# A change to a kernel

A Trainium2 kernel in Tile. Each change is traced through the code before it is run; then its result is given, and at the end why.

## The inputs

The reference program's inputs, by name, type and shape:

~~~text
L0_attn_x: float32 [2, 1024, 256]
L0_attn_Wq: float32 [256, 256]
L0_attn_bq: float32 [256]
L0_attn_Wk: float32 [256, 64]
L0_attn_bk: float32 [64]
L0_attn_Wv: float32 [256, 64]
L0_attn_bv: float32 [64]
L0_attn_Wo: float32 [256, 256]
L0_attn_bo: float32 [256]
L0_ffn_w_gate: int8 [256, 1024]
L0_ffn_w_up: int8 [256, 1024]
L0_ffn_w_down: int8 [1024, 256]
L0_ffn_s_gate: float32 [1024]
L0_ffn_s_up: float32 [1024]
L0_ffn_s_down: float32 [256]
L1_attn_Wq: float32 [256, 2048]
L1_attn_Wk: float32 [256, 2048]
L1_attn_Wv: float32 [256, 2048]
L1_attn_Wa: float32 [256, 16]
L1_attn_ba: float32 [16]
L1_attn_Wb: float32 [256, 16]
L1_attn_bb: float32 [16]
L1_attn_Wg: float32 [256, 2048]
L1_attn_Wo: float32 [2048, 256]
L1_attn_conv_q_w: float32 [2048, 1, 4]
L1_attn_conv_q_b: float32 [2048]
L1_attn_conv_k_w: float32 [2048, 1, 4]
L1_attn_conv_k_b: float32 [2048]
L1_attn_conv_v_w: float32 [2048, 1, 4]
L1_attn_conv_v_b: float32 [2048]
L1_attn_ln_w: float32 [128]
L1_attn_ln_b: float32 [128]
L1_ffn_up_weight: float32 [1024, 256]
L1_ffn_down_weight: float32 [256, 1024]
L1_ffn_up_scale: float32 [1024]
L1_ffn_down_scale: float32 [256]
L1_ffn_output_scale: float32 [1]
~~~

## The kernel

This version passes the check below. Parts that the changes do not touch are left out, as marked.

~~~python
from contextlib import ExitStack
from functools import partial
from itertools import chain
import numpy as np
import concourse.bass as bass
import concourse.tile as tile
from concourse import mybir
from concourse._compat import with_exitstack
F32 = mybir.dt.float32
F32R = mybir.dt.float32r
I8 = mybir.dt.int8
I32 = mybir.dt.int32
# ... lines 13 to 15 left out
PSUM = bass.MemoryType.PSUM
P = 128
B, T, E = 2, 1024, 256
NT = B * T // P
# ... lines 20 to 25 left out
H, DK, KS = 16, 128, 4
SCALE = DK ** -0.5
HP = 2
NS = H // HP
HT = 512
HC = HT // P
# ... lines 32 to 34 left out
U = HP * HC
EPS = 1e-5
NEG = -1e30
def constants():
    i, j = np.arange(P)[:, None], np.arange(P)[None, :]
    ident = (i == j).astype(np.float32)
    freqs = (np.float32(10000.0) ** (-(2.0 * np.arange(D // 2, dtype=np.float32)) / D)).astype(np.float32)
    theta = np.arange(1, T + 1, dtype=np.float32)[:, None] * freqs
    cos, sin = np.cos(theta).astype(np.float32), np.sin(theta).astype(np.float32)
    cosT = np.tile(np.concatenate([cos, cos], 1).T, (P // D, 1))
    sinT = np.tile(np.concatenate([-sin, sin], 1).T, (P // D, 1))
    causal = np.where(j <= i, 0.0, NEG).astype(np.float32)
    idl = np.broadcast_to(np.eye(SB, dtype=np.float32), (P, SB, SB))
    ib = np.tile(np.eye(BL, dtype=np.float32), (Q, 1))
    pat = np.zeros((P, G), np.float32)
    for g in range(G):
        pat[ROW * g + 3 * D : ROW * g + 3 * D + 2, g] = 1.0
    return {
# ... lines 53 to 55 left out
        "c_ident": ident,
        "c_rope": np.stack([cosT, sinT], axis=1),
        "c_mask": np.stack([ident, causal.T], axis=1),
    }
LEAD, SETTLE = 1.7, 0.28
SPLIT = 0.75
NEXT = 3
DELAY = 7
FSTEP = 3
GBUFS = 3
AHEAD = 4
# ... lines 67 to 75 stand in the diff
    def link(self, made):
        if self.strict and self.last is not None:
            self.tc.add_manual_dep(
                made.ins, self.last.ins.name,
                mybir.DependencyInfo(mybir.DependencyClass.NoSync, mybir.DependencyReason.DATA), reason="order",
            )
        self.last = made
        self.count += 1
        return made
def delta_rule(
    tc, a, w1d, xs, ident, load_tokens, store_tokens, mm3, sub_low, rsqrt, layernorm, open_pool, gx, gates, halves,
    before, out, up_scale, down_scale, te,
):
# ... lines 89 to 91 left out
    early = open_pool(left, "dearly", "left", 2)
    conv_pool = open_pool(left, "dconv", "left")
    x2 = open_pool(cols, "dx", "left", 2)
    pools = {}
    dram = left.enter_context(tc.tile_pool(name="ddram", bufs=2, space=bass.MemoryType.DRAM))
    ps_p = open_pool(left, "ps_p", "left", 2, PSUM)
    ps_m = open_pool(left, "ps_m", "left", 2, PSUM)
    def open_late():
        pools["late"] = open_pool(right, "dlate", "right", 2)
        pools["w"] = open_pool(outer, "dw", "right")
        for name, bufs in (("c", 2), ("t", 1), ("l", 1)):
            pools[name] = open_pool(right, "ps_" + name, "right", bufs, PSUM)
# ... lines 104 to 107 left out
    def half_tile(pool, tag, bufs):
        return pool.tile([P, HT], F32, name=tag, tag=tag, bufs=bufs)
    def bank(pool, tag, name):
        return pool.tile([P, HT], F32, name=name, tag=tag)
    def q4(t):
        return t.rearrange("p (c t) -> p c t", t=P)
    cw = load(a["conv_w"], [P, 3, H, KS], "cw")
    cb = load(a["conv_b"], [P, 3, H], "cb")
    lnw = load(a["ln_w"], [P, 1], "lnw")
    lnb = load(a["ln_b"], [P, 1], "lnb")
    nc.vector.tensor_scalar(lnw, lnw, -0.5, None, ALU.mult)
    nc.vector.tensor_scalar(lnb, lnb, 0.5, None, ALU.mult)
    X = cst.tile([3 * BL, 2 * U, 2 * BL], F32, name="X", tag="X")
    nc.gpsimd.memset(X, 0.0)
    lo = cst.tile([P, 2 * U, BL], F32, name="lo", tag="lo")
    dt = cst.tile([P, 2 * U, BL], F32, name="dt", tag="dt")
# ... lines 124 to 126 left out
    halos = cst.tile([P, 3, H, KS - 1], F32, name="halos", tag="halos")
    ends = cst.tile([P, 3, H, KS - 1], F32, name="ends", tag="ends")
    def decay(hi, hd, which, tag):
        t = half_tile(early if tag == "da" else pools["w"], tag, 2)
        nc.sync.dma_start(out=t, in_=halves[hi]["dec"][which, hd].partition_broadcast(P))
        return t
    def weights(m, s):
        w = []
        for part in range(2):
            pool, name = pools["w"] if m == "g" else x2, f"w{m}{part}"
            t = pool.tile([P, 2, HP * P], F32R, name=name, tag=name, bufs=2 if m == "k" else 1)
            nc.sync.dma_start(
                out=t.bitcast(F32),
                in_=w1d[m, part][:, s * HP * P : (s + 1) * HP * P].rearrange("(k p) f -> p k f", p=P),
            )
# ... lines 142 to 148 stand in the diff
    def project(m, i, h):
        hi, s = place(i)
        if h == 0 and ("w" + m) not in st[i]:
            st[i]["w" + m] = weights(m, s)
        wh, wl = st[i]["w" + m]
        xh, xl = halves[hi]["xh"], halves[hi]["xl"]
        pp = bank(ps_p, "p", "pp")
        hs = slice(h * P, (h + 1) * P)
        for k in range(2):
            mm3(pp, wh[:, k, hs], wl[:, k, hs], xh[:, k, :], xl[:, k, :], k == 0, k == 1)
        return pp
    def carry(n):
        nc.gpsimd.memset(ends[:, n], 0.0)
        for d in range(1, KS):
            part = early.tile([P, H, KS - 1], F32, name="part", tag="tmp")
            w = cw[:, n, :, KS - 1 - d : KS - d].to_broadcast([P, H, d])
            nc.gpsimd.tensor_mul(part[:, :, 0:d], halos[:, n, :, KS - 1 - d :], w)
            nc.gpsimd.tensor_add(ends[:, n, :, 0:d], ends[:, n, :, 0:d], part[:, :, 0:d])
    def conv(m, i, h, bufs, pp):
# ... lines 168 to 212 stand in the diff
                te.link(nc.tensor.matmul(pkk[:, t], lhsT=k[:, t], rhs=k[:, t], start=True, stop=True))
            nc.vector.scalar_tensor_tensor(
# ... lines 215 to 221 stand in the diff
        else:
            st[i]["d1"] = st[i - 1]["d1"]
        for q in range(Q):
            r = slice(q * BL, (q + 1) * BL)
            nc.sync.dma_start(
                out=st[i]["d1"][q, n * U : (n + 1) * U].rearrange("u j t -> j u t"), in_=lt[r, :, r]
            )
    def split_block(i):
        t = early.tile([P, 2 * SB * SB], F32, name="ll", tag="ll", bufs=1)
        b = lambda n: t[:, n * SB * SB : (n + 1) * SB * SB].rearrange("p (j t) -> p j t", t=SB)
        return b(0), b(1), t
    def blocks(i, psum):
        NB = Q * 2 * U
        ll, tt, dd = split_block(i)
        d1 = st[i]["d1"]
        for h in range(2):
            r = slice(h * SB, (h + 1) * SB)
            nc.sync.dma_start(
                out=ll[h * NB : (h + 1) * NB], in_=d1.rearrange("q u j t -> (q u) j t")[:, r, r]
            )
        nc.sync.dma_start(out=tt.rearrange("p c r -> p (c r)"), in_=a["c_idl"])
        for q in range(Q):
# ... lines 244 to 249 stand in the diff
            n, m = j + 1, SB - 1 - j
            tmp = early.tile([P, 64], F32, name="tmp", tag="tmp")
            tm = tmp[:, 0 : n * m].rearrange("p (c r) -> p c r", r=m)
            nc.vector.tensor_mul(
# ... lines 254 to 260 stand in the diff
            out=d2_.rearrange("h q u c r -> (h q u) (c r)"), in_=tt.rearrange("p c r -> p (c r)")
        )
        for q in range(Q):
            for h in range(2):
                o = q * BL + h * SB
                nc.sync.dma_start(
                    out=dt[o : o + SB, :, h * SB : (h + 1) * SB], in_=d2_[h, q].rearrange("u c r -> c u r")
                )
# ... lines 269 to 275 stand in the diff
        with tc.high_priority():
# ... lines 277 to 300 stand in the diff
        p1 = bank(*psum, "p1").rearrange("p (u t) -> p u t", t=BL)
        with tc.high_priority():
# ... lines 303 to 389 stand in the diff
        for c in chunks:
            for h in range(HP):
                n = (c - c1) * HP + h
                oc, r1 = o[:, c, h, :], rs[:, n : n + 1]
                how = (NORM if i < last else NORM_LAST)[n]
                if how == "A":
                    nc.scalar.activation(oc, oc, AF.Identity, bias=nb[:, n : n + 1], scale=r1)
# ... lines 397 to 405 stand in the diff
            y = half_tile(pools["late"], "y", 1)[:, 0 : nc_ * P]
            nc.scalar.activation(pt, pt, AF.Identity, bias=lnb, scale=lnw)
            nc.vector.scalar_tensor_tensor(y, st[i]["gt", h][:, t1], 1.0, pt, ALU.add, ALU.mult)
            yh = pools["late"].tile([P, HT], F32R, name="yh", tag="yh", bufs=2)[:, 0 : nc_ * P]
            yl = pools["late"].tile([P, HT], F32R, name="yl", tag="yl", bufs=2)[:, 0 : nc_ * P]
# ... lines 411 to 418 stand in the diff
                    t = slice((c0 + c) * P, (c0 + c + 1) * P)
                    yh, yl = ys[h]
                    mm3(pf[:, c, :], yh[:, t], yl[:, t], wo[0][:, h, :], wo[1][:, h, :], h == 0, h == HP - 1)
            xc = x[:, c1 + c0 : c1 + c0 + 2, :]
            nc.vector.tensor_add(xc, pf, xc)
# ... lines 424 to 448 stand in the diff
            for h in range(HP):
                r = slice(h * P, (h + 1) * P)
                te.link(nc.tensor.matmul(
                    pr[:, r], lhsT=st[i]["v", h][:, t], rhs=ident, start=True, stop=(M is None), is_transpose=True
                ))
# ... lines 454 to 468 stand in the diff
                keep = dict(tag="S", bufs=NS) if c == HC - 1 else dict(tag="M")
                Mn = pools["late"].tile([P, HP * P], F32, name="M", **keep)
                for h in range(HP):
                    r = slice(h * P, (h + 1) * P)
# ... lines 473 to 484 stand in the diff
                if M is not None:
                    te.link(nc.tensor.matmul(po[:, r], lhsT=st[i]["q", h][:, t], rhs=M[:, r], start=True, stop=False))
                te.link(nc.tensor.matmul(
                    po[:, r], lhsT=st[i]["at", h][:, t], rhs=wc[:, r], start=(M is None), stop=True
# ... lines 489 to 505 stand in the diff
        for n in range(4):
            k, c = n // 2, n % 2 * HT
# ... lines 508 to 529 stand in the diff
            if hi == ends:
                x = halves[hi]["x"]
            else:
                x = ring("x2l", [P, HC, E], F32, gx)
                nc.sync.dma_start(
                    out=x, in_=xs[hi * HT : (hi + 1) * HT, :].rearrange("(n p) e -> p n e", p=P)
                )
            for n in range(0, nc_, 2):
                if hi == ends:
                    while not halves[hi].get("done", 0) > c0 + n:
                        yield 0.5
                pt = bank(ps_p, "p", "pt").rearrange("p (k t) -> p k t", k=2)
                for k in range(2):
                    for i in range(2):
                        te.link(nc.tensor.transpose(
                            pt[:, k, i * P : (i + 1) * P], x[:, c0 + n + i, k * P : (k + 1) * P], ident
                        ))
                t = slice(n * P, (n + 2) * P)
                nc.scalar.copy(xh[:, :, t], pt)
                for k in range(2):
                    sub_low(nc.vector, xl[k][:, t], pt[:, k, :], xh[:, k, t])
                yield 0.5
            po = [bank(pools["l"], "l", "po")[:, w_], bank(ps_m, "m", "po")[:, w_]]
            for f in range(NF + 1):
                if f < NF:
                    ph = bank(ps_p, "p", "ph")[:, w_]
                    for k in range(2):
# ... lines 557 to 563 stand in the diff
                    yield 0.86 * nc_ / HC
                if f > 0:
                    g = f - 1
# ... lines 567 to 573 stand in the diff
            for d in range(2):
                nc.scalar.activation(ys[d][:, w_], po[d], AF.Copy, scale=down_scale[:, d : d + 1])
            for n in range(0, nc_, 2):
                pt = bank(ps_p, "p", "pt").rearrange("p (c e) -> p c e", e=E)
                for i in range(2):
                    for d in range(2):
                        t = slice((n + i) * P, (n + i + 1) * P)
                        te.link(nc.tensor.transpose(pt[:, i, d * P : (d + 1) * P], ys[d][:, t], ident))
                xc = x[:, c0 + n : c0 + n + 2, :]
                nc.vector.tensor_add(xc, pt, xc)
# ... lines 584 to 653 stand in the diff
def tile_two_layers(ctx: ExitStack, tc: tile.TileContext, a, out):
    nc = tc.nc
    te = InLine(tc)
    const = ctx.enter_context(tc.tile_pool(name="const", bufs=1))
    drams = ctx.enter_context(tc.tile_pool(name="drams", bufs=1, space=bass.MemoryType.DRAM))
    xs = drams.tile([B * T, E], F32, name="xs", tag="xs")
    def load(pool, src, shape, dtype=F32, name=None, eng=None):
        t = pool.tile(shape, dtype, name=name, tag=name)
        (eng or nc.sync).dma_start(out=t, in_=src)
# ... lines 663 to 669 left out
    ident = load(const, a["c_ident"], [P, P], name="ident")
    def load_tokens(pool, n, count, bufs=1, tag="xtok"):
        t = pool.tile([P, count, E], F32, name="xtok", tag=tag, bufs=bufs)
        nc.sync.dma_start(out=t, in_=xs[n * P : (n + count) * P, :].rearrange("(n p) e -> p n e", p=P))
        return t
    def store_tokens(dst, n, t):
        nc.sync.dma_start(out=dst[n * P : (n + t.shape[1]) * P, :].rearrange("(n p) e -> p n e", p=P), in_=t)
    def rsqrt(y, var, v, t, eps=EPS, eng=None):
        nc.vector.tensor_scalar(v, var, eps, None, ALU.add)
        nc.vector.tensor_scalar(t.bitcast(I32), v.bitcast(I32), 1, None, ALU.logical_shift_right)
        nc.vector.tensor_scalar(y.bitcast(I32), t.bitcast(I32), -1, 0x5F3759DF, ALU.mult, ALU.add)
        for _ in range(3):
            if eng is None:
                nc.vector.tensor_mul(t, y, y)
                nc.vector.scalar_tensor_tensor(t, t, -0.5, v, ALU.mult, ALU.mult)
                nc.vector.scalar_tensor_tensor(y, t, 1.5, y, ALU.add, ALU.mult)
            else:
                eng.tensor_mul(t, y, y)
                eng.tensor_mul(t, t, v)
                eng.tensor_scalar(t, t, -0.5, 1.5, ALU.mult, ALU.add)
                eng.tensor_mul(y, y, t)
    def layernorm(pool, x, t0, n, tag="ln"):
        m = pool.tile([P, n, 11], F32, name=tag, tag=tag)
        for i in range(n):
            nc.vector.bn_stats(m[:, i, 5:11], x[:, t0 + i, :])
            nc.vector.bn_aggr(m[:, i, 0:2], m[:, i, 5:11])
        rsqrt(m[:, :, 2], m[:, :, 1], m[:, :, 3], m[:, :, 4])
        for i in range(n):
            nc.vector.tensor_scalar(
                x[:, t0 + i, :], x[:, t0 + i, :], m[:, i, 0:1], m[:, i, 2:3], ALU.subtract, ALU.mult
            )
    def transpose_split(psum, tag, x, hi, lo, n, col):
        pt = psum.tile([P, 2, 2 * P], F32, name="pt", tag=tag)
        for k in range(2):
            for i in range(2):
                te.link(nc.tensor.transpose(pt[:, k, i * P : (i + 1) * P], x[:, n + i, k * P : (k + 1) * P], ident))
        nc.scalar.copy(hi[:, :, col : col + 2 * P], pt)
        sub_low(nc.vector, lo[:, :, col : col + 2 * P], pt, hi[:, :, col : col + 2 * P])
    def mm3(out, lhi, llo, rhi, rlo, k0=True, k1=True):
        te.link(nc.tensor.matmul(out, lhsT=lhi, rhs=rhi, start=k0, stop=False))
        te.link(nc.tensor.matmul(out, lhsT=lhi, rhs=rlo, start=False, stop=False))
        te.link(nc.tensor.matmul(out, lhsT=llo, rhs=rhi, start=False, stop=k1))
# ... lines 712 to 717 left out
    w1d = {}
    def split_weights(pool):
        for m in "kqvgo":
            for part in range(2):
                shape = [H * P, E] if m == "o" else [E, H * P]
                w1d[m, part] = drams.tile(shape, F32, name=f"w1{m}{part}", tag=f"w1{m}{part}")
# ... lines 724 to 746 left out
    def open_pool(group, name, side, bufs=1, space=bass.MemoryType.SB):
        return group.enter_context(tc.tile_pool(name=name, bufs=bufs, side=side, space=space))
    halves = [dict() for _ in range(2 * B)]
    def gates(hi, raw, psum):
# ... lines 751 to 754 left out
        ge = hv["ge"] = gx.tile([P, H, HC], F32, name="ge", tag="ge")
        dec = hv["dec"] = drams.tile([2, H, HT], F32, name=f"dec{hi}", tag=f"dec{hi}")
        bank = lambda name: psum[0].tile([P, HT], F32, name=name, tag=psum[1])
# ... lines 758 to 772 left out
        nc.scalar.activation(ab, pab, AF.Sigmoid, bias=bab)
# ... lines 774 to 787 left out
        dg = raw()[0:H, 0 : H * HC].rearrange("h (g c) -> h g c", c=HC)
# ... lines 789 to 793 left out
        te.link(nc.tensor.matmul(pe, lhsT=ones, rhs=dg.rearrange("h g c -> h (g c)"), start=True, stop=True))
# ... lines 795 to 878 left out
    def project(b, m, half, xs):
        xh, xl = xs
        c0, nr = m * P, (P, P, 64)[m]
        c = slice(half * 512, half * 512 + 512)
        tt = []
        pp = ps_s.tile([P, 2, 512], F32, name="pp", tag="s")
        for r in range(2):
            w0 = c0 + r * 320
            for k in range(2):
                n = P if r else nr
                mm3(pp[0:n, r, :], whi[:, k, w0 : w0 + n], wlo[:, k, w0 : w0 + n],
                    xh[:, k, :], xl[:, k, :], k == 0, k == 1)
            t = work.tile([P, 512], F32, name="t", tag="t", bufs=4)
            nc.vector.scalar_tensor_tensor(
                t[0:nr], pp[0:nr, r, :], bqk[0:nr, 2 * m + r : 2 * m + r + 1], rope[0:nr, r, c], ALU.add, ALU.mult
            )
            tt.append(t)
        if m == 2:
            if half == 0:
                pool, tag, bufs = (work2, "es", 4) if b == 0 else (work, "xf", 1)
                vts[b] = pool.tile([P, 2, 512], F32, name="vt", tag=tag, bufs=bufs)
            nc.scalar.activation(vts[b][:, half, :], pp[:, 1, :], AF.Identity, bias=bqk[:, 5:6])
        t = tt[0]
        eng = nc.vector if b == 0 and m != 1 else nc.gpsimd
        eng.tensor_add(t[0:nr], t[0:nr], tt[1][0:nr])
        hi = work.tile([P, 512], F32R, name="hi", tag="hi")
        lo = work.tile([P, 512], F32R, name="lo", tag="lo")
        nc.scalar.copy(hi[0:nr], t[0:nr])
        sub_low(eng, lo[0:nr], t[0:nr], hi[0:nr])
        hf, lf = hi.bitcast(F32), lo.bitcast(F32)
        if m < 2:
            for s, src in enumerate((hf, hf, lf)):
                nc.sync.dma_start(
                    out=qds[b][m][:, :, s * D : s * D + D, c].rearrange("k g r t -> (k g) r t"), in_=src
                )
        else:
            for s, src in enumerate((hf, lf, hf)):
                nc.sync.dma_start(out=kds[b][:, s * D : s * D + D, c], in_=src[0:64, :])
# ... lines 917 to 928 left out
        for c0 in range(0, T, T // nh):
# ... lines 930 to 1050 left out
    def layer_out(b, ih):
        for n in range(4 * ih, 4 * ih + 4):
            po = ps_e.tile([P, E], F32, name="po", tag="e")
            for k in range(2):
                te.link(nc.tensor.matmul(
                    po, lhsT=yTs[b, k][:, n * P : (n + 1) * P], rhs=wout["w"][:, k, :], start=(k == 0), stop=(k == 1)
# ... lines 1057 to 1060 left out
    def first_pass():
        for b in range(B):
# ... lines 1063 to 1069 left out
            for kv in range(HKV):
# ... lines 1071 to 1078 left out
                if b + 1 < B and kv >= NEXT:
# ... lines 1080 to 1082 left out
                    if n < 2:
                        if half == 0:
                            clear_rows(b + 1, n)
                        xs = xcols[b + 1][half]
# ... lines 1087 to 1095 left out
    def second_pass():
        late = []
# ... lines 1098 to 1114 left out
    def open_ffn(group):
        wfp = open_pool(group, "wffn", "right")
        tiles = []
# ... lines 1118 to 1130 left out
        def new(tag, shape, bufs, dtype=F32):
            return pool.tile(shape, dtype, name=tag, tag=tag, bufs=bufs)
        def block(n):
# ... lines 1134 to 1137 left out
            hs = []
            po = [ps_o.tile([P, E], F32, name="po", tag="o") for _ in range(2)]
            for f in range(NF + 2):
                if f < NF:
# ... lines 1142 to 1150 left out
                    h, hh, hl = (
# ... lines 1152 to 1182 left out
        def run(blocks):
            for n in blocks:
                yield from block(n)
        gpool = open_pool(gate_group, "graw", "right", GBUFS)
        def gate0():
            return gates(0, lambda t=F32: gpool.tile([P, HT], t, name="graw", tag="graw"), (ps_h, "h"))
# ... lines 1189 to 1222 left out
    for _ in part0:
# ... lines 1224 to 1226 left out
    def rest():
        yield from ffn0(range(TB, NT, 2))
        ffn_group.close()
        l0.close()
# ... lines 1231 to 1293 left out
~~~

## The check

Each version is built for the chip and then run in the instruction-level simulator with its race detector on. The run must end, and the outputs must be finite and agree with the reference within bounds. A version can fail by a data race, a semaphore race, a deadlock, NaN or inf, wrong values, a read of memory that it has not written, or a refusal by the build. The simulator fills memory that was never written with NaN and refuses most reads of bytes that still belong to an earlier tile. Tile gives a tile its slot at its first write; tiles of one tag take their slots in the order in which the code first writes them, while other ready work may be reordered; a deadlock over slots is found when the kernel is built.

## Change 1, to the kernel above

~~~diff
--- before.py
+++ after.py
@@ -67,9 +67,38 @@
 START = 29
 RAW = 4
 NORM, NORM_LAST = 'PDAPDAPD', 'DDADADAA'
-KEYS, OTHERS, FIRST_OTHERS, RECUR, RESTS, GATES, LEVELS, TAIL = 4.8, 10.8, 15.2, 9.6, 4.4, 3.1, 24.2, 1.7
-FFN0, FFN1, FFN1_LAST, FFN1_TAIL = 15.0, 2.0, 8.0, 1.0
-LEVEL_STEPS = 7.0, 1.5, 1.5, 3.0, 1.7, 2.7, 0.509, 2.908
+UNIT, GAP = 120, 10
+AT_ROWS, AT_QUERIES, AT_KC, AT_GATE, AT_SCORES = 1, 31, (42, 52), 61, (71, 81)
+AT_KEYS, AT_DECAY, AT_TRIANGLE = 91, 113, (131, 141, 146)
+AT_BLOCKS, BLOCK_STEP = (44, 52), 3.5
+AT_LEVELS = 43, 53, 73, 83, 103, 113, 132, 142
+AT_FFN = 24
+AT_FINISH, AT_HALF = (41, 51, 101, 111), (10, 20, 40, 40)
+FFN0, FFN1, FFN1_LAST, FFN1_TAIL = 7.6, 22.0, 27.0, 40.0
+class Places:
+    def __init__(self, te):
+        self.te, self.streams, self.count, self.held = te, [], 0, 0
+    def add(self, gen, at, base=None, share=None, chain=False):
+        self.count += 1
+        self.streams.append([at, self.count, gen, at if base is None else base, share, chain])
+    def run(self, end, idle=()):
+        while True:
+            due = sorted(p for p in self.streams if p[0] < end)
+            if not due:
+                return
+            p = due[0]
+            if p[5] and self.te.count < self.held + 4:
+                p = next((o for o in due if o[4]), p)
+            before = self.te.count
+            w = next(p[2], None)
+            if w is None:
+                self.streams.remove(p)
+            elif p[4]:
+                p[0] += w * UNIT / p[4]
+            else:
+                p[0] = max(p[0], p[3] + w)
+            if p[5] and self.te.count > before:
+                self.held = self.te.count
 class InLine:
     def __init__(self, tc):
         self.tc, self.strict, self.last, self.count = tc, False, None, 0
@@ -142,7 +171,7 @@
             w.append(t)
         return w
     st = [dict() for _ in range(B * 2 * NS)]
-    tails, state = [], [None] * NS
+    state, lines = [None] * NS, Places(te)
     last = B * 2 * NS - 1
     def place(i):
         return divmod(i, NS)
@@ -168,45 +197,48 @@
         hi, s = place(i)
         n, hd = "qkv".index(m), s * HP + h
         acc = half_tile(early if m == "k" else conv_pool, m, bufs)
-        nc.scalar.activation(
-            acc, pp, AF.Identity, bias=cb[:, n, hd : hd + 1], scale=cw[:, n, hd, KS - 1 : KS]
-        )
-        if hi % 2 == 0:
-            nc.scalar.copy(halos[:, n, hd, :], pp[:, HT - KS + 1 :])
-        for d in range(1, KS):
-            nc.vector.scalar_tensor_tensor(
-                acc[:, d:], pp[:, 0 : HT - d], cw[:, n, hd, KS - 1 - d : KS - d], acc[:, d:], ALU.mult, ALU.add
-            )
+        with tc.high_priority():
+            nc.scalar.activation(
+                acc, pp, AF.Identity, bias=cb[:, n, hd : hd + 1], scale=cw[:, n, hd, KS - 1 : KS]
+            )
+            if hi % 2 == 0:
+                nc.scalar.copy(halos[:, n, hd, :], pp[:, HT - KS + 1 :])
+            for d in range(1, KS):
+                nc.vector.scalar_tensor_tensor(
+                    acc[:, d:], pp[:, 0 : HT - d], cw[:, n, hd, KS - 1 - d : KS - d], acc[:, d:], ALU.mult, ALU.add
+                )
         if hi % 2:
             if s == 0 and h == 0:
                 carry(n)
             nc.vector.tensor_add(acc[:, 0 : KS - 1], acc[:, 0 : KS - 1], ends[:, n, hd, :])
         nc.scalar.activation(acc, acc, AF.Silu)
         st[i][m, h] = acc
-    def keys(i):
+    def keys(i, t0):
         hi, s = place(i)
         col = halves[hi]["col"]
-        lt = early.tile([P, U, P], F32, name="lt", tag="lt", bufs=5)
-        st[i]["lt"] = lt
-        nc.gpsimd.memset(lt[:, :, 0:1], 0.0)
-        dec = [decay(hi, s * HP + h, 0, "da") for h in range(HP)]
         pps = [project("k", i, h) for h in range(HP)]
         if i < last:
             st[i + 1]["wk"] = weights("k", place(i + 1)[1])
         for h in range(HP):
             conv("k", i, h, 10, pps[h])
-        yield 1.3 * HP
+        yield t0 + AT_DECAY - AT_KEYS
+        lt = early.tile([P, U, P], F32, name="lt", tag="lt", bufs=5)
+        st[i]["lt"] = lt
+        nc.gpsimd.memset(lt[:, :, 0:1], 0.0)
         for h in range(HP):
             hd = s * HP + h
+            dec = decay(hi, hd, 0, "da")
             d1 = early.tile([P, HC, P], F32, name="d1", tag="raw", bufs=RAW)
             nc.gpsimd.affine_select(
                 d1, col[:, :, hd].unsqueeze(2).to_broadcast([P, HC, P]),
                 pattern=[[0, HC], [1, P]], compare_op=ALU.is_equal, fill=0.0, base=0, channel_multiplier=-1,
             )
             e = half_tile(early, "at", 10)
-            nc.vector.tensor_tensor_scan(e, dec[h], d1.rearrange("p c t -> p (c t)"), 0.0, ALU.mult, ALU.add)
+            nc.vector.tensor_tensor_scan(e, dec, d1.rearrange("p c t -> p (c t)"), 0.0, ALU.mult, ALU.add)
             st[i]["at", h] = e
-            k = st[i]["k", h]
+        for h in range(HP):
+            yield t0 + AT_TRIANGLE[h] - AT_KEYS
+            e, k = st[i]["at", h], st[i]["k", h]
             pkk = bank(ps_m, "m", "pkk")
             for c in range(HC):
                 t = slice(c * P, (c + 1) * P)
@@ -215,7 +247,7 @@
                 lt[:, h * HC : (h + 1) * HC, 1:P], q4(pkk)[:, :, 1:P], SCALE, q4(e)[:, :, 0 : P - 1],
                 ALU.mult, ALU.mult,
             )
-            yield 1.1
+        yield t0 + AT_TRIANGLE[2] - AT_KEYS
         n = i % 2
         if n == 0:
             st[i]["d1"] = dram.tile([Q, 2 * U, BL, BL], F32, name="d1_", tag="d1_")
@@ -244,6 +276,7 @@
             nc.sync.dma_start(
                 out=lo[q * BL : q * BL + SB, :, SB:BL], in_=d1[q, :, 0:SB, SB:BL].rearrange("u j t -> j u t")
             )
+        yield AT_BLOCKS[1]
         wide = bank(*psum, "pi")[:, 0 : SB * SB].rearrange("p (c r) -> p c r", r=SB)
         nc.scalar.copy(wide, tt)
         for j in range(SB - 1):
@@ -254,7 +287,7 @@
                 tm, wide[:, 0:n, j : j + 1].to_broadcast([P, n, m]), ll[:, j : j + 1, j + 1 : SB].to_broadcast([P, n, m])
             )
             nc.vector.tensor_sub(wide[:, 0:n, j + 1 : SB], wide[:, 0:n, j + 1 : SB], tm)
-            yield 0.3
+            yield AT_BLOCKS[1] + BLOCK_STEP * (j + 1)
         nc.scalar.copy(tt, wide)
         d2_ = dram.tile([2, Q, 2 * U, SB, SB], F32, name="d2_", tag="d2_")
         nc.sync.dma_start(
@@ -269,7 +302,6 @@
         nc.vector.transpose(dd, dt.rearrange("p u t -> p (u t)"))
         st[i]["dd"] = dd.rearrange("p (u t) -> p u t", t=BL)
     def levels(i, psum):
-        yield LEVEL_STEPS[0]
         dd = st[i]["dd"]
         quarter = [slice(q * BL, (q + 1) * BL) for q in range(Q)]
         p0 = bank(*psum, "p0").rearrange("p (u t) -> p u t", t=BL)
@@ -277,24 +309,23 @@
             for v in range(2 * U):
                 for r in quarter:
                     te.link(nc.tensor.matmul(p0[r, v, :], lhsT=lo[r, v, :], rhs=dd[r, v, :], start=True, stop=True))
-        yield LEVEL_STEPS[1]
         n0 = early.tile([P, 2 * U, BL], F32, name="n0", tag="tt", bufs=1)
         nc.vector.scalar_tensor_tensor(
             n0, p0, -1.0, ib.unsqueeze(1).to_broadcast([P, 2 * U, BL]), ALU.mult, ALU.add
         )
+        yield AT_LEVELS[1]
         px = bank(*psum, "px").rearrange("p (u t) -> p u t", t=BL)
         with tc.high_priority():
             for v in range(2 * U):
                 for r in quarter:
                     te.link(nc.tensor.matmul(px[r, v, :], lhsT=dt[r, v, :], rhs=n0[r, v, :], start=True, stop=True))
-        yield LEVEL_STEPS[2]
         nc.scalar.copy(X[0 : 3 * BL, :, 0:BL], px[0 : 3 * BL])
         nc.scalar.copy(X[quarter[1], :, BL : 2 * BL], px[quarter[1]])
         nc.vector.transpose(dd.rearrange("p u t -> p (u t)"), px.rearrange("p u t -> p (u t)"))
         for n in range(2):
             for r in quarter:
                 nc.scalar.copy(st[i + n]["lt"][r, :, r], dd[r, n * U : (n + 1) * U])
-        yield LEVEL_STEPS[3]
+        yield AT_LEVELS[2]
         b0, b1, b2, b3 = [slice(q * BL, (q + 1) * BL) for q in range(Q)]
         A, Z = slice(0, 64), slice(64, 128)
         us = [(n * U + u, st[i + n]["lt"], u) for n in range(2) for u in range(U)]
@@ -303,87 +334,109 @@
             for v, lt, u in us:
                 te.link(nc.tensor.matmul(p1[b1, v, :], lhsT=lt[b0, u, b1], rhs=X[b0, v, 0:BL], start=True, stop=True))
                 te.link(nc.tensor.matmul(p1[b3, v, :], lhsT=lt[b2, u, b3], rhs=X[b2, v, 0:BL], start=True, stop=True))
-        yield LEVEL_STEPS[4]
         n1 = early.tile([P, 2 * U, BL], F32, name="n1", tag="tt", bufs=1)
         for r in (b1, b3):
             nc.scalar.activation(n1[r], p1[r], AF.Copy, scale=-1.0)
+        yield AT_LEVELS[3]
         p2 = bank(*psum, "p2").rearrange("p (u t) -> p u t", t=BL)
         with tc.high_priority():
             for v, lt, u in us:
                 te.link(nc.tensor.matmul(p2[b0, v, :], lhsT=n1[b1, v, :], rhs=lt[b1, u, b1], start=True, stop=True))
                 te.link(nc.tensor.matmul(p2[b1, v, :], lhsT=lt[b1, u, b1], rhs=n1[b1, v, :], start=True, stop=True))
                 te.link(nc.tensor.matmul(p2[b2, v, :], lhsT=n1[b3, v, :], rhs=lt[b3, u, b3], start=True, stop=True))
-        yield LEVEL_STEPS[5]
         nc.vector.tensor_copy(X[b1, :, 0:BL], p2[b1])
         for n in range(2):
             lt = st[i + n]["lt"]
             nc.scalar.copy(lt[b0, :, b1], p2[b0, n * U : (n + 1) * U])
             nc.scalar.copy(lt[b2, :, b3], p2[b2, n * U : (n + 1) * U])
         for n in range(2):
+            yield AT_LEVELS[4 + 2 * n]
             p3 = bank(*psum, "p3").rearrange("p (u t) -> p u t", t=64)
             with tc.high_priority():
                 for v, lt, u in us[n * U : (n + 1) * U]:
                     te.link(nc.tensor.matmul(p3[Z, u, :], lhsT=lt[A, u, Z], rhs=X[A, v, :], start=True, stop=True))
-            yield LEVEL_STEPS[6]
             n3 = early.tile([P, U, 64], F32, name="n3", tag="n3", bufs=1)
             nc.scalar.activation(n3[Z], p3[Z], AF.Copy, scale=-1.0)
+            yield AT_LEVELS[5 + 2 * n]
             p4 = bank(*psum, "p4").rearrange("p (u t) -> p u t", t=64)
             with tc.high_priority():
                 for v, lt, u in us[n * U : (n + 1) * U]:
                     te.link(nc.tensor.matmul(p4[A, u, :], lhsT=n3[Z, u, :], rhs=lt[Z, u, Z], start=True, stop=True))
             nc.scalar.copy(st[i + n]["lt"][A, :, Z], p4[A])
-            yield LEVEL_STEPS[7]
-    def others(i):
-        for m in "qv":
-            pps = [project(m, i, h) for h in range(HP)]
-            for h in range(HP):
-                conv(m, i, h, 4, pps[h])
-            yield 1.3 * HP
+    def pair(m, i):
+        pps = [project(m, i, h) for h in range(HP)]
         for h in range(HP):
-            e, k, q = st[i]["at", h], st[i]["k", h], st[i]["q", h]
-            pk = bank(ps_m, "m", "pk")
-            for c in range(HC):
-                t = slice(c * P, (c + 1) * P)
-                te.link(nc.tensor.transpose(pk[:, t], k[:, t], ident))
-            kc = conv_pool.tile([P, HC, P], F32, name="kc", tag="kc", bufs=4)
-            nc.vector.scalar_tensor_tensor(
-                kc, q4(pk), -SCALE, q4(e)[:, :, P - 1 : P].to_broadcast([P, HC, P]), ALU.mult, ALU.mult
-            )
-            st[i]["kc", h] = kc
-            pkq = bank(ps_m, "m", "pkq")
-            for c in range(HC):
-                t = slice(c * P, (c + 1) * P)
-                te.link(nc.tensor.matmul(pkq[:, t], lhsT=k[:, t], rhs=q[:, t], start=True, stop=True))
-            nc.vector.scalar_tensor_tensor(e, pkq, -SCALE, e, ALU.mult, ALU.mult)
-            yield 1.3
-    def rest_of(i):
+            conv(m, i, h, 4, pps[h])
+    def key_rows(i, h):
+        k, e = st[i]["k", h], st[i]["at", h]
+        pk = bank(ps_m, "m", "pk")
+        for c in range(HC):
+            t = slice(c * P, (c + 1) * P)
+            te.link(nc.tensor.transpose(pk[:, t], k[:, t], ident))
+        kc = conv_pool.tile([P, HC, P], F32, name="kc", tag="kc", bufs=4)
+        nc.vector.scalar_tensor_tensor(
+            kc, q4(pk), -SCALE, q4(e)[:, :, P - 1 : P].to_broadcast([P, HC, P]), ALU.mult, ALU.mult
+        )
+        st[i]["kc", h] = kc
+    def scores(i, h):
+        e, k, q = st[i]["at", h], st[i]["k", h], st[i]["q", h]
+        pkq = bank(ps_m, "m", "pkq")
+        for c in range(HC):
+            t = slice(c * P, (c + 1) * P)
+            te.link(nc.tensor.matmul(pkq[:, t], lhsT=k[:, t], rhs=q[:, t], start=True, stop=True))
+        nc.vector.scalar_tensor_tensor(e, pkq, -SCALE, e, ALU.mult, ALU.mult)
+    def decays(i):
         hi, s = place(i)
-        dec = [decay(hi, s * HP + h, 1, "dg") for h in range(HP)]
-        for h in range(HP):
-            q, k = st[i]["q", h], st[i]["k", h]
-            gs = dec[h]
-            nc.gpsimd.tensor_mul(q, q, gs)
-            nc.gpsimd.tensor_mul(q4(k)[:, :, 1:P], q4(k)[:, :, 1:P], q4(gs)[:, :, 0 : P - 1])
-            yield 0.2
+        st[i]["dg"] = [decay(hi, s * HP + h, 1, "dg") for h in range(HP)]
+    def decayed(i, h):
+        q, k, gs = st[i]["q", h], st[i]["k", h], st[i]["dg"][h]
+        nc.gpsimd.tensor_mul(q4(k)[:, :, 1:P], q4(k)[:, :, 1:P], q4(gs)[:, :, 0 : P - 1])
+        nc.gpsimd.tensor_mul(q, q, gs)
+    def gate(i):
         pps = [project("g", i, h) for h in range(HP)]
         for h in range(HP):
             g = half_tile(pools["late"], "gt", 5)
             nc.scalar.activation(g, pps[h], AF.Tanh, scale=0.5)
             st[i]["gt", h] = g
-        yield 1.3 * HP
-    def finish(i, wo, o, chunks):
+    def others(i):
+        pair("v", i)
+        yield AT_QUERIES
+        pair("q", i)
+        for h in range(HP):
+            yield AT_KC[h]
+            key_rows(i, h)
+        if i > 0:
+            yield AT_GATE
+            decays(i)
+            gate(i)
+        for h in range(HP):
+            yield AT_SCORES[h]
+            scores(i, h)
+            if i > 0:
+                decayed(i, h)
+    def rest_of_first():
+        decays(0)
+        for h in range(HP):
+            decayed(0, h)
+        yield AT_GATE
+        gate(0)
+    def finish(i, o, m, chunks, places):
         hi, s = place(i)
         if s == 0:
             halves[hi]["x"] = load_tokens(pools["late"], hi * HC, HC)
         x = halves[hi]["x"]
+        if chunks[0] == 0:
+            st[i]["wo"] = []
+            for part in range(2):
+                t = pools["late"].tile([P, HP, E], F32R, name=f"wo{part}", tag=f"wo{part}", bufs=1)
+                nc.sync.dma_start(
+                    out=t.bitcast(F32),
+                    in_=w1d["o", part][s * HP * P : (s + 1) * HP * P, :].rearrange("(h p) e -> p h e", p=P),
+                )
+                st[i]["wo"].append(t)
+        wo = st[i]["wo"]
         c1, nc_ = chunks[0], len(chunks)
         t1 = slice(c1 * P, (c1 + nc_) * P)
-        m = pools["late"].tile([P, HC * HP, 6], F32, name="om", tag="om")[:, 0 : nc_ * HP, :]
-        for c in chunks:
-            for h in range(HP):
-                st6 = pools["late"].tile([P, 6], F32, name="ost", tag="ost")
-                nc.vector.bn_stats(st6, o[:, c, h, :])
-                nc.vector.bn_aggr(m[:, (c - c1) * HP + h, 0:2], st6)
         rs, nb = m[:, :, 2], m[:, :, 3]
         rsqrt(rs, m[:, :, 1], m[:, :, 4], m[:, :, 5], EPS * SCALE * SCALE, nc.gpsimd if i < last else None)
         nc.vector.scalar_tensor_tensor(nb, m[:, :, 0], -1.0, rs, ALU.mult, ALU.mult)
@@ -397,9 +450,9 @@
                 else:
                     eng = nc.gpsimd if how == "P" else nc.vector
                     eng.tensor_scalar(oc, oc, m[:, n, 0:1], r1, ALU.subtract, ALU.mult)
-        yield 0
         ys = []
         for h in range(HP):
+            yield places[h]
             pt = bank(pools["t"], "t", "pt")[:, 0 : nc_ * P]
             for c in chunks:
                 te.link(nc.tensor.transpose(pt[:, (c - c1) * P : (c - c1 + 1) * P], o[:, c, h, :], ident))
@@ -411,8 +464,8 @@
             (nc.gpsimd.tensor_copy if i < last else nc.scalar.copy)(yh, y)
             sub_low(nc.gpsimd if i < last else nc.vector, yl, y, yh)
             ys.append((yh, yl))
-            yield 0.45 * nc_ / HC
         for c0 in range(0, nc_, 2):
+            yield places[2 + c0 // 2]
             pf = bank(pools["t"], "t", "pf").rearrange("p (c e) -> p c e", e=E)
             for c in range(2):
                 for h in range(HP):
@@ -424,25 +477,27 @@
             if s == NS - 1:
                 layernorm(gx, x, c1 + c0, 2)
                 halves[hi]["done"] = c1 + c0 + 2
-            yield 1.74
-        if s == NS - 1:
-            if hi < 2 * B - 1:
-                store_tokens(xs, hi * HC, x)
-            yield 0
+        if s == NS - 1 and hi < 2 * B - 1:
+            store_tokens(xs, hi * HC, x)
     def recur(i):
         hi, s = place(i)
         ge = halves[hi]["ge"]
         M = state[s] if hi % 2 else None
-        wo = []
-        for part in range(2):
-            t = pools["late"].tile([P, HP, E], F32R, name=f"wo{part}", tag=f"wo{part}", bufs=1)
-            nc.sync.dma_start(
-                out=t.bitcast(F32),
-                in_=w1d["o", part][s * HP * P : (s + 1) * HP * P, :].rearrange("(h p) e -> p h e", p=P),
-            )
-            wo.append(t)
         lt = st[i]["lt"]
         o = pools["late"].tile([P, HC, HP, P], F32, name="o", tag="o")
+        m = pools["late"].tile([P, HC * HP, 6], F32, name="om", tag="om")
+        def moments(c):
+            for h in range(HP):
+                st6 = pools["late"].tile([P, 6], F32, name="ost", tag="ost")
+                nc.vector.bn_stats(st6, o[:, c, h, :])
+                nc.vector.bn_aggr(m[:, c * HP + h, 0:2], st6)
+            part = HC // 2 if i == last else HC
+            if c % part == part - 1:
+                chunks = range(c + 1 - part, c + 1)
+                at = i * UNIT + 3 * GAP * (c + 1) + 3
+                lines.add(finish(
+                    i, o, m[:, chunks[0] * HP : (c + 1) * HP, :], chunks, AT_HALF if i == last else AT_FINISH
+                ), at, at if i == last else (i + 1) * UNIT)
         for c in range(HC):
             t = slice(c * P, (c + 1) * P)
             pr = bank(pools["c"], "c", "pr")
@@ -454,15 +509,20 @@
                 if M is not None:
                     te.link(nc.tensor.matmul(pr[:, r], lhsT=st[i]["k", h][:, t], rhs=M[:, r], start=False, stop=True))
             prs = pools["late"].tile([P, HP * P], F32, name="prs", tag="prs")
-            nc.scalar.copy(prs, pr[:, 0 : HP * P])
-            yield 0.9
+            with tc.high_priority():
+                nc.scalar.copy(prs, pr[:, 0 : HP * P])
+            if c:
+                yield 3 * GAP * c + 2
+                moments(c - 1)
+            yield 3 * GAP * c + GAP
             pw = bank(pools["c"], "c", "pw")
             for h in range(HP):
                 r = slice(h * P, (h + 1) * P)
                 te.link(nc.tensor.matmul(pw[:, r], lhsT=lt[:, h * HC + c, :], rhs=prs[:, r], start=True, stop=True))
             wc = pools["late"].tile([P, HP * P], F32, name="wc", tag="wc")
-            nc.scalar.copy(wc, pw[:, 0 : HP * P])
-            yield 0.9
+            with tc.high_priority():
+                nc.scalar.copy(wc, pw[:, 0 : HP * P])
+            yield 3 * GAP * c + 2 * GAP
             Mn = None
             if hi % 2 == 0 or c < HC - 1:
                 pm = bank(pools["c"], "c", "pm")
@@ -473,12 +533,13 @@
                     te.link(nc.tensor.matmul(pm[:, r], lhsT=st[i]["kc", h][:, c, :], rhs=wc[:, r], start=True, stop=True))
                 for h in range(HP):
                     r = slice(h * P, (h + 1) * P)
-                    if M is None:
-                        nc.vector.tensor_copy(Mn[:, r], pm[:, r])
-                    else:
-                        nc.vector.scalar_tensor_tensor(
-                            Mn[:, r], M[:, r], ge[:, s * HP + h, c : c + 1], pm[:, r], ALU.mult, ALU.add
-                        )
+                    with tc.high_priority():
+                        if M is None:
+                            nc.vector.tensor_copy(Mn[:, r], pm[:, r])
+                        else:
+                            nc.vector.scalar_tensor_tensor(
+                                Mn[:, r], M[:, r], ge[:, s * HP + h, c : c + 1], pm[:, r], ALU.mult, ALU.add
+                            )
             po = bank(pools["c"], "c", "po")
             for h in range(HP):
                 r = slice(h * P, (h + 1) * P)
@@ -489,17 +550,14 @@
                 ))
             nc.scalar.copy(o[:, c, :, :].rearrange("p h t -> p (h t)"), po[:, 0 : HP * P])
             M = Mn
-            if i == last and c in (HC // 2 - 1, HC - 1):
-                tails.append(finish(i, wo, o, range(c + 1 - HC // 2, c + 1)))
-            yield 0.6
+            yield 3 * GAP * (c + 1) + (2 if c == HC - 1 else 0)
         state[s] = M
-        if i < last:
-            tails.append(finish(i, wo, o, range(HC)))
+        moments(HC - 1)
     def raws(dtype=F32):
         return early.tile([P, KS - 1 + HT], dtype, name="raw", tag="raw", bufs=RAW)[:, 0:HT]
     def last_ffn():
         def ring(tag, shape, dtype=F32R, pool=early):
-            bufs = {"k": 10, "at": 10, "lt": 5, "ll": 1, "tt": 1, "wq0": 1, "wq1": 1, "wv0": 1, "wv1": 1}.get(tag, 2)
+            bufs = {"k": 10, "at": 10, "lt": 5}.get(tag, 2)
             return pool.tile(shape, dtype, name="s" + tag, tag=tag, bufs=bufs)
         up = [ring("k", [P, HT]) for _ in range(4)]
         dn = [ring("at", [P, 2, E]) for _ in range(4)]
@@ -508,22 +566,25 @@
             raw = raws()
             nc.sync.dma_start(out=raw, in_=a["up"][k * P : (k + 1) * P, c : c + HT])
             nc.scalar.activation(up[n], raw, AF.Sign)
-            yield 0
             raw = raws().rearrange("p (k e) -> p k e", e=E)
             nc.sync.dma_start(
                 out=raw, in_=a["dn"][2 * n * P : (2 * n + 2) * P, :].rearrange("(k p) e -> p k e", p=P)
             )
             nc.scalar.activation(dn[n], raw, AF.Sign)
-            yield 0
-        parts = [ring("lt", [P, 2, HT]) for _ in range(3)]
-        hs = [ring(tag, [P, HT], F32) for tag in ("ll", "tt")]
-        places = []
-        for tags in (("wk0", "wk0", "wk1", "wk1"), ("wq0", "wq1", "wv0", "wv1")):
-            t = [ring(tag, [P, HT], F32R if n < 2 else F32, x2) for n, tag in enumerate(tags)]
-            places.append((t[:2], t[2:]))
+        yield 0
+        parts = [[t[:, n] for n in range(2)] for t in (ring("lt", [P, 2, HT]) for _ in range(2))]
+        parts.append([raws(F32R) for _ in range(2)])
+        hs = [ring("da", [P, HT], F32) for _ in range(2)]
+        places = [(
+            [ring("wk0", [P, HT], F32R, x2) for _ in range(2)], [ring("wk1", [P, HT], F32, x2) for _ in range(2)]
+        )]
         ends = 2 * B - 1
         pieces = [(hi, 0, HC) for hi in range(ends)] + [(ends, c, HC // 2) for c in range(0, HC, HC // 2)]
         for j, (hi, c0, nc_) in enumerate(pieces):
+            if j == 1:
+                places.append((
+                    [ring("k", [P, HT]) for _ in range(2)], [ring("at", [P, HT], F32) for _ in range(2)]
+                ))
             xl, ys = places[j % 2]
             xh = ring("x2h", [P, 2, HT], F32R, gx)
             w_ = slice(0, nc_ * P)
@@ -557,7 +618,7 @@
                         w = up[2 * k + f // 4][:, f % 4 * P : (f % 4 + 1) * P]
                         te.link(nc.tensor.matmul(ph, lhsT=w, rhs=xh[:, k, w_], start=(k == 0), stop=False))
                         te.link(nc.tensor.matmul(ph, lhsT=w, rhs=xl[k][:, w_], start=False, stop=(k == 1)))
-                    h, (hh, hl) = hs[f % 2][:, w_], [parts[f % 3][:, i, w_] for i in range(2)]
+                    h, (hh, hl) = hs[f % 2][:, w_], [parts[f % 3][i][:, w_] for i in range(2)]
                     nc.scalar.activation(h, ph, AF.Relu, scale=up_scale[:, f : f + 1])
                     nc.vector.tensor_copy(hh, h)
                     sub_low(nc.vector if f % 2 == 0 else nc.gpsimd, hl, h, hh)
@@ -567,7 +628,7 @@
                     for d in range(2):
                         for i in range(2):
                             te.link(nc.tensor.matmul(
-                                po[d], lhsT=dn[g // 2][:, g % 2, d * P : (d + 1) * P], rhs=parts[g % 3][:, i, w_],
+                                po[d], lhsT=dn[g // 2][:, g % 2, d * P : (d + 1) * P], rhs=parts[g % 3][i][:, w_],
                                 start=(g == 0 and i == 0), stop=(g == NF - 1 and i == 1),
                             ))
                     yield 0.86 * nc_ / HC
@@ -584,70 +645,53 @@
                 layernorm(gx, x, c0 + n, 2, "lf")
                 store_tokens(out, hi * HC + c0 + n, xc)
                 yield 0.5
-    def rest():
-        while tails:
-            w = next(tails[0], None)
-            if w is None:
-                tails.pop(0)
-            else:
-                yield w
-    def merge(parts, aside=None, chain=None):
-        parts = [[g, w, 0.0, True] for g, w in parts]
-        if aside:
-            parts.append([*aside, 0.0, False])
-        held = None
-        if chain:
-            chain = [*chain, 0.0, True]
-            parts.append(chain)
-        while any(p[3] for p in parts):
-            free = [p for p in parts if not (p is chain and held is not None and te.count < held + 4)]
-            p = min(free or parts, key=lambda p: p[2] / p[1])
-            w = next(p[0], None)
-            if w is None:
-                parts.remove(p)
-            else:
-                p[2] += w
-            if p is chain:
-                held = te.count
     def drain(g):
         for _ in g:
             pass
     for i in range(-AHEAD, last + 1):
         te.strict = i >= 0
+        t = i * UNIT
         if i == -2:
             drain(blocks(0, (ps_m, "m")))
             drain(before)
         if i == -1:
-            merge([(keys(3), KEYS)])
+            drain(keys(3, 0))
             drain(levels(0, (ps_m, "m")))
             open_late()
-        n = i + AHEAD - 1
-        parts = []
-        if n % 2 == 1 and 3 <= n <= last:
-            drain(blocks(n - 1, (pools["l"], "l")))
-        if n % 2 == 0 and 4 <= n <= last + 1:
-            parts.append((levels(n - 2, (pools["l"], "l")), LEVELS))
-        if i != -1 and i + AHEAD <= last:
-            parts.append((keys(i + AHEAD), KEYS))
+        if i < -1:
+            lines.add(keys(i + AHEAD, 0), t)
+        elif i >= 0 and i + AHEAD <= last:
+            lines.add(keys(i + AHEAD, AT_KEYS), t + AT_KEYS, t)
         if i == -2:
-            parts.append((others(0), FIRST_OTHERS))
-        elif 0 <= i + 1 <= last:
-            parts.append((rest_of(0) if i == -1 else chain(others(i + 1), rest_of(i + 1)), OTHERS))
-        if i >= 0 and tails:
-            parts.append((rest(), RESTS))
+            lines.add(others(0), t)
+        elif i == -1:
+            lines.add(rest_of_first(), t)
+        elif 0 <= i < last:
+            lines.add(others(i + 1), t + AT_ROWS, t)
+        if i >= 0:
+            lines.add(recur(i), t, chain=True)
+            if i % 2 == 0 and i + 2 <= last:
+                lines.add(blocks(i + 2, (pools["l"], "l")), t + AT_BLOCKS[0], t)
+            if i % 2 == 1 and i + 1 <= last:
+                lines.add(levels(i + 1, (pools["l"], "l")), t + AT_LEVELS[0], t)
         hi, s = place(i + AHEAD + 1)
         if s == 0 and 0 < hi < 2 * B:
-            parts.append((gates(hi, raws, (ps_m, "m")), GATES))
+            lines.add(gates(hi, raws, (ps_m, "m")), t, share=3.1)
+        if i == -AHEAD:
+            lines.add(before, t, share=FFN0)
         if i == START:
             ffn1 = last_ffn()
-        aside = None
-        if i < -1:
-            aside = before, FFN0
-        elif i >= START:
-            aside = ffn1, FFN1_LAST if i == last else FFN1
-        merge(parts, aside, (recur(i), RECUR) if i >= 0 else None)
-    merge([(rest(), TAIL)], (ffn1, FFN1_TAIL))
-    drain(ffn1)
+            next(ffn1)
+        if i == START + 1:
+            lines.add(ffn1, t + AT_FFN, share=FFN1)
+        for p in lines.streams:
+            if i == last and p[4] == FFN1:
+                p[4] = FFN1_LAST
+        lines.run(t + UNIT)
+    for p in lines.streams:
+        if p[4]:
+            p[4] = FFN1_TAIL
+    lines.run(np.inf)
     for g in (outer, right, cols, left):
         g.close()
 @with_exitstack
~~~

### Trace

**Step 1. The hunks in order.**
- Constants: weights go; places come in (`UNIT`, `AT_*`), with a class `Places` that runs the generator with the smallest position.
- `conv`: same operations, under `high_priority`.
- `keys`: "lt" and "da" are written later, with absolute yields.
- `blocks`, `levels`: yields only.
- `others`, `rest_of`: split into `pair`, `key_rows`, `scores`, `decays`, `decayed`, `gate`.
- `finish`: loads `wo0`/`wo1` (`bufs=1`) itself, takes `m` from `recur`, and yields `places[...]`.
- `recur`: `moments(c)` writes "om" and adds `finish` to `lines`.
- `last_ffn`: rings move to "raw", "da", "k", "at".
- The driver: `merge` is replaced by `lines.run(t + UNIT)`.

**Step 2. How does `Places` order streams?** `due = sorted(p for p in self.streams if p[0] < end)` takes the least position. A yield `w` without a share sets `p[0] = max(p[0], p[3] + w)`, that is, base + w. The chain exception only substitutes a stream with a share; it moves no unshared position. The unique `count` settles ties before generators are compared. So the positions fix the code order.

**Step 3. The start.** `keys(0)`, `keys(1)` run at i = -4, -3 with yields 22, 40, 50, 55, all inside 120. At i = -2 `drain(blocks(0, ...))` finds `st[0]["d1"]`, filled by both. `drain(before)` leaves an exhausted generator in `lines`; `next(p[2], None)` gives None and it is removed. `others(0)` ends at 81, before `rest_of_first` at i = -1. Nothing is missing there.

**Step 4. Do `blocks` and `levels` run after their data?** For even i, `blocks(i+2)` starts at t+44. `keys(i+3)` was added at i-1 and ends at place 146, which is t+26. `levels(i+1)` at odd i finishes the first `lt` at 113, before `recur(i+1)` reads it at 130. The second is written at 142, that is 22 into the next unit, ahead of `recur(i+2)`. The order holds.

**Step 5. `recur` and `moments`.** Yields for c=0 are 10, 20, 30; for c=1 they are 32, 40, 50, 60; for c=3 the end is 122. `moments(c-1)` comes at 32, 62, 92, and `moments(3)` at 122. Each reads `o[:, c]`, written by `nc.scalar.copy(o[:, c, :, :]...)` in the trip before. `m` has 8 rows; the slice for both halves of `last` is rows 0:4 and 4:8, and `finish` indexes from `c - c1`. The indices agree.

**Step 6. `wo` in the middle of the run.** For i < last, `finish(i)` is added at `i*120 + 123` with base `(i+1)*120`. Relative to that base it loads `wo` at 3, transposes at 41 and 51, and runs its `pf` matmuls at 101 and 111. The next load is at 123. One slot of `wo0` is enough here: all readers precede the next writer.

**Step 7. `wo` at the last i.** Take T = 31*120. `finish(30)` has base T: load at T+3, transposes T+41 and T+51, `pf` for c0=0 at T+101, `pf` for c0=2 at T+111. In `recur(31)`, `part = HC // 2` = 2, so `moments(1)`, run at T+62, adds a first `finish(31, ...)` at `31*120 + 3*10*2 + 3` = T+63, base also T+63, with `AT_HALF = (10, 20, 40, 40)`. It runs at T+63 (load of `wo`), T+73, T+83, and its `pf` at T+103.
The code order is therefore: `pf` of 30 (first), `pf` of 31, `pf` of 30 (second).

**Step 8. Can the single `wo` slot bear that order?** The first `finish(31)` has `chunks[0] == 0`, so it writes a new `wo0` with `bufs=1`. That first write needs the slot of `wo0` of 30, whose release depends on all its accessors, among them the `mm3(...)` at T+111. The matmul at T+103 reads the new `wo[0][:, h, :]`, so it needs that DMA. All of `mm3` goes through `te.link`, and `te.strict = i >= 0` is true at 31: each PE instruction gets a dependency on the previous one. So the matmul at T+111 comes after the matmul at T+103. The cycle is:
- `pf` of 31 at T+103 waits for the load of `wo` of 31;
- that load waits for the release of `wo` of 30;
- the release waits for `pf` of 30 at T+111;
- that one is linked behind `pf` of 31.

**Step 9. Could another order of the streams avoid it?** `finish(30)` cannot be ahead of T+111: its last yield is `places[3]` = 111 from base T, and `max` never lowers a position. `finish(31)` cannot be late: no chain or share applies to it, and T+103 sorts before T+111. The adding stream `recur(31)` can be passed over by the count rule, but only while a shared stream is due; it keeps the smallest position and is retried, since later unshared streams are not chosen past it. The interleaving is fixed.

**Step 10. `yh` and `yl` have the same cycle.** Both have `bufs=2`. `finish(30)` fills both slots at 41 and 51 and reads them until T+111. `finish(31)` writes new ones at T+73 and T+83, which wait for T+111, while its own matmul at T+103 reads them. This is a second closed loop, independent of `wo`.

**Step 11. The old driver.** Its `tails` list was drained strictly from `tails[0]`, so one `finish` ended before the next began. The new `lines` drops that rule, and nothing printed replaces it.

**Step 12. `last_ffn`.** "k" and "at" have 10 slots each. Four new tiles of each at i=29 take those of 27 and 28; the later pair takes those of 29, whose readers in `recur(29)` stand earlier. "raw" has four slots and `parts` keeps two; the last `keys` is at i=27 and the last `gates` at i=19. "da" has no later user. The pools close as before.

**Step 13. Weighing.** The data and index checks close. The interleaved `finish(30)` and `finish(31)` form a slot cycle against the PE's linked order on every schedule, and a slot deadlock is found when the kernel is built, before any value is computed. The forecast is a deadlock.

Verdict before the run: it deadlocks (chance of passing: 4 in 100).

### Result

The version deadlocked.

~~~text
DeadlockException: Deadlock detected!
Tile wo0_26321 (needed by I-26322, InstDMACopy from kernel.py::432) is waiting for a slot of tag 'wo0' (without tag= or offset=, a tile's tag is its name) of pool 'dlate' (bufs=1); all of that tag's slots are held by wo0_26064.
Tile wo1_26323 (needed by I-26324, InstDMACopy from kernel.py::432) is waiting for a slot of tag 'wo1' (without tag= or offset=, a tile's tag is its name) of pool 'dlate' (bufs=1); all of that tag's slots are held by wo1_26066.
Tile yh_26379 (needed by I-26381, InstTensorCopy from kernel.py::464) is waiting for a slot of tag 'yh' (without tag= or offset=, a tile's tag is its name) of pool 'dlate' (bufs=2); all of that tag's slots are held by yh_26195, yh_26235.
Tile y_26414 (needed by I-26416, InstTensorScalarPtr from kernel.py::461) is waiting for a slot of tag 'y' (without tag= or offset=, a tile's tag is its name) of pool 'dlate' (bufs=1); all of that tag's slots are held by y_26376.
Tile pf_26471 (needed by I-26472, InstMatmult from kernel.py::753) is waiting for a slot of tag 't' of pool 'ps_t' (bufs=1); all of that tag's slots are held by pt_26411.
If the tiles on a line above must be live at the same time, raise bufs= for their tag or give some of them another tag.
  line 1334, in kernel: with tile.TileContext(nc, schedule_with_timeline_sim=True) as tc:
~~~

## Trying a fix

Steps 7, 8 and 10 found it: `wo0_26321`, `wo1_26323` and `yh_26379` of `finish(31)` await slots freed only by `finish(30)`'s later `pf_26471`. That tile itself awaits `pt_26411`, stuck behind `y_26414`. The repair must end `finish(30)` before T+63; delaying `finish(31)` would interleave its halves.

~~~diff
--- before.py
+++ after.py
@@ -75,4 +75,5 @@
 AT_FFN = 24
 AT_FINISH, AT_HALF = (41, 51, 101, 111), (10, 20, 40, 40)
+AT_BEFORE_LAST = 41, 51, 55, 59
 FFN0, FFN1, FFN1_LAST, FFN1_TAIL = 7.6, 22.0, 27.0, 40.0
 class Places:
@@ -497,5 +498,6 @@
                 at = i * UNIT + 3 * GAP * (c + 1) + 3
                 lines.add(finish(
-                    i, o, m[:, chunks[0] * HP : (c + 1) * HP, :], chunks, AT_HALF if i == last else AT_FINISH
+                    i, o, m[:, chunks[0] * HP : (c + 1) * HP, :], chunks,
+                    AT_HALF if i == last else AT_BEFORE_LAST if i == last - 1 else AT_FINISH
                 ), at, at if i == last else (i + 1) * UNIT)
         for c in range(HC):
~~~

With `AT_BEFORE_LAST`, `finish(30)` runs its `pf` matmuls at T+55 and T+59, before `finish(31)` starts at T+63. The halves of 31 stay apart: the first ends at T+103, the second starts at T+123. No tile or byte is added. The remaining risk is a fault in the tail of `last_ffn` that the deadlock hid; its slot counts appear to close, so a pass is likely. Chance of passing: 85 in 100.

The patched version passed the check.

The run confirms that this placement passes in the simulator; the patched version was not run on a chip. It cures the fault and gives up the late `pf` places of `finish(30)`. "Freed only by `finish(30)`'s later `pf_26471`" is loose: both `pf` read the slots, the last at T+111, and `pf_26471` is likely that of T+101. "Must end `finish(30)` before T+63" is too strict: by the printed slots, no loop closes if its last `pf` stands before the second transpose group of `finish(31)` at T+83. Delaying `finish(31)` need not interleave its halves either, since the second half can be moved as well.

## Why change 1 failed

A tile's slot is free only after all accessors of the old tile. This rule comes from Tile's model; that PE instructions keep code order comes from `te.link`. At T+83 the second transpose group of `finish(31)` holds the one slot of tag `t` until its `y` is written, so the loop already closes at the `pf` of T+101. Before the change, `tails[0]` was drained to its end before the next `finish`. The patch cures the fault for the check.

On a chip. The build stops while the instructions are being ordered, so no program exists and nothing reaches a chip.

The trace in hindsight. Steps 7 and 8 decided it, with the code order of T+101, T+103 and T+111 against one `wo` slot, and step 10 adds `yh`; these hold. Step 6 is false where it says "For i < last": for i = 30 the next load stands at T+63, before the `pf` matmuls of `finish(30)`, as step 7 then finds. The account is incomplete: it leaves out the single `y` slot and the single slot of tag `t`, by which the loop closes before the linked matmuls of T+103 matter. In the patched version `finish(30)` ends at T+59, before `finish(31)` starts at T+63, so none of these loops can form. No deciding step rested on left-out lines.

To carry over. When a queue that drained one generator at a time becomes placement by position, lay out the positions of two consecutive instances, the last ones with their special offsets above all. Check each tag with few slots, PSUM included, for a new tile written in code before the old tile's last reader on the linked engine. Such an overlap closes a loop only when that last reader itself stands behind something that needs the new tile.
